# A change to a kernel

A Trainium2 kernel in raw Bass. Each change is traced through the code before it is run; then its result is given, and at the end why.

## The inputs

From the reference program:

~~~python
kernel_name = 'mk_gps_d1_gnn_r8_cc8d86'
~~~

The reference program's inputs, by name, type and shape:

~~~text
x: float32 [1250, 512]
src: int32 [41250]
dst: int32 [41250]
L0_gnn_lin_W: float32 [512, 512]
L0_gnn_lin_b: float32 [512]
L0_gnn_lin_a: float32 [512]
L0_gnn_conv_W1: float32 [2, 512, 512]
L0_gnn_conv_b1: float32 [2, 512]
L0_gnn_conv_a: float32 [2]
L0_gnn_conv_W2: float32 [2, 512, 512]
L0_gnn_conv_b2: float32 [2, 512]
L0_gnn_bn_gamma: float32 [2, 512]
L0_gnn_bn_beta: float32 [2, 512]
L0_mix_w_qkv: float32 [512, 1536]
L0_mix_w_out: float32 [512, 512]
L0_mix_b_out: float32 [512]
L0_mix_ln_scale: float32 [512]
L0_ffn_gfc1_w: float32 [512, 512]
L0_ffn_gfc1_b: float32 [512]
L0_ffn_gfc2_w: float32 [8, 512]
L0_ffn_gfc2_b: float32 [8]
L0_ffn_W1: float32 [256, 512]
L0_ffn_b1: float32 [256]
L0_ffn_W2: float32 [512, 256]
L0_ffn_b2: float32 [512]
L0_ffn_ln_g: float32 [512]
L0_ffn_ln_b: float32 [512]
L0_ffn_tv_W1: float32 [8, 256, 512]
L0_ffn_tv_b1: float32 [8, 256]
L0_ffn_tv_W2: float32 [8, 512, 256]
L0_ffn_tv_b2: float32 [8, 512]
L0_ffn_tv_ln_g: float32 [8, 512]
L0_ffn_tv_ln_b: float32 [8, 512]
~~~

## The kernel

This version passes the check below. Parts that the changes do not touch are left out, as marked.

~~~python
from contextlib import ExitStack
import concourse.bass as bass
from concourse import mybir
F32 = mybir.dt.float32
F16 = mybir.dt.float16
I32 = mybir.dt.int32
ALU = mybir.AluOpType
ACT = mybir.ActivationFunctionType
AX = mybir.AxisListType
N, D, H, F, E, L, EDGES = 1250, 512, 8, 256, 8, 2, 41250
DH = D // H
P = 125
T = N // P
P16 = P // 16 * 16
POOL_NORM = 2
KB = D // 128
FB = F // 128
CH = 2 * P
J = N // CH
COLS = EDGES // P
WIN = 50
NWIN = N // WIN
# ... lines 23 to 36 left out
TURN = {"xn": 0, "mix": HT, "bn": HT + 1, "x2": HT + 1 + 3 * L, "out": 2 * HT + 1 + 3 * L}
# ... lines 38 to 40 left out
COL = {}
for _name, _n in (("lin_b", 4), ("lin_a", 4), ("b1", 8), ("b2", 8), ("gamma", 8), ("beta", 8), ("conv_a", 2),
                  ("gfc1_b", 4), ("ffn_b1", 2), ("tv_b1", 16), ("gfc2_b", 8), ("gfc2_bc", 1)):
    COL[_name] = (sum(n for _, n in COL.values()), _n)
NCOL = sum(n for _, n in COL.values())
WEIGHTS = ["lin", "up0", "k", "q", "v", "out", "down0", "up1", "down1", "gate"]
SLOTS = 3
AT_ONCE = 5
GROUP = 32
GROUPS = 128 // GROUP
SETS = E // GROUPS
S_B, LOW_ROW = 64.0, 32
WINDOWS = {"up0": 4, "k": 6, "v": 10, "mix": 5}
# ... lines 54 to 59 left out
USES = {
    "z": [("qv", 2 * T, "dve", 0), ("ctx", 2, "dve", 1), ("m", KB, "dve", 1)],
    "n": [("mix", T, "dve", 0), ("ffn2", T, "dve", 0)],
    "t": [("lin", 20, "act", 0), ("k", 20, "dve", 0), ("agg0", 20, "act", 0), ("down0", 20, "act", 0),
          ("agg1", 20, "act", 0), ("down1", 20, "act", 0), ("gate", 20, "act", 0), ("ffn1", 10, "act", 0)],
# ... lines 65 to 69 left out
RING = {"z": 4, "n": 2, "t": 4, "x": 2, "y": 2, "u": 4}
BANKS_FROM = {"qv": ("t", "k", (17, 18, 19, 20)), "mix": ("z", "m", (3, 4)), "agg0": ("n", "mix", (0, 0, T - 1, T)),
              "ffn2": ("t", "ffn1", (7, 8)), "up1": ("x", "qt", (T - 1, T, 0, 0)), "rows": ("u", "up1", (T - 1, T)),
              "gnn": ("u", "up1", (T - 3, T - 2))}
def before(family, phase, who=None, high=False):
# ... lines 75 to 97 left out
assert WINDOWS["up0"] == T - UP_LAG and WINDOWS["k"] == (KB * J - 1) // K_EVERY and WINDOWS["v"] == T and WINDOWS["mix"] < T - 3
READER = {"lin": ("t", "lin"), "up0": ("x", "up0"), "k": ("t", "k"), "q": ("z", "qv", QV.index(("q", T - 1)) + 1), "v": ("z", "qv"), "out": ("z", "m"),
          "down0": ("t", "down0"), "up1": ("u", "up1"), "down1": ("t", "down1"), "gate": ("t", "gate")}
def gps_block(nc, dram):
    with ExitStack() as ctx:
# ... lines 103 to 106 left out
        ps = ctx.enter_context(nc.psum_tensor("ps", [128, 8, 512], F32))
        def bank(family, slot):
            if family == "t":
                return ps[:, slot, 0:CH]
            return ps[:, {"z": 0, "n": 2, "x": 4, "y": 6, "u": 4}[family] + slot, :]
# ... lines 112 to 115 left out
        late = sb("late", [128, 2 * T * D + N * T // 2])
# ... lines 117 to 122 left out
        def tr32(r):
            return r[:, 0:KB * N].rearrange("p (k n) -> p k n", k=KB)
        def tr16(r, blocks=KB):
            return r[:, 0:blocks * N].bitcast(F16).rearrange("p (h k n) -> p h k n", h=2, k=blocks)
# ... lines 127 to 131 left out
        q_nat, q_t = nat32(r3), tr16(r1)
        v_nat = nat16(r4)
        mm = r5[:, 0:KB * D].bitcast(F16).rearrange("p (h k n) -> p h k n", h=2, k=KB)
# ... lines 135 to 140 left out
        tv = late[:, 0:2 * E * KB * F].rearrange("p (w e n) -> p w e n", w=2, e=E)
# ... lines 142 to 147 left out
        assert WEIGHTS.index("gate") % SLOTS == 0
# ... lines 149 to 153 left out
        tvrow = ohs[0:E, 2 * KB * CH:2 * KB * CH + 6 * D].bitcast(F32).rearrange("e (r c) -> e r c", r=3)
# ... lines 155 to 157 left out
        g_stack = gate_tile(0, SETS * GROUP).rearrange("p (s i) -> p s i", s=SETS)
        of_group, in_group = gate_tile(128, GROUP), gate_tile(192, GROUPS)
        g_own, g_picked = gate_tile(208, SETS), gate_tile(224, E).rearrange("p (s e) -> p s e", s=SETS)
        b2_ones = ohs[:, OHS - 128:OHS]
        general = ohs[0:P, 0:3 * (P + WK)].rearrange("p (b n) -> p b n", b=3)
        lo_a = r1[0:P, 0:LO_TILES * N // 2].bitcast(F16).rearrange("p (h d) -> p h d", h=LO_TILES)
        lo_b = ohs[0:P, OHS - (T - LO_TILES) * N:].rearrange("p (h d) -> p h d", h=T - LO_TILES)
        ident = sb("ident", [128, 128])
        cols = sb("cols", [128, NCOL])
# ... lines 167 to 184 left out
        stat = sb("stat", [128, KB * J * 6])
# ... lines 186 to 192 left out
        kmax = sb("kmax", [128, KB, J])
        kneg = sb("kneg", [128, KB])
        ksum = sb("ksum", [128, KB])
        krec = sb("krec", [128, KB])
        qmax = sb("qmax", [P, T, H])
        row_sum, row_minus, row_square = (qmax[:, :, h] for h in range(3))
        qsum = sb("qsum", [P, T, H])
        ctx16 = sb("ctx16", [128, 2, KB, 128], F16)
        bias_a, lin_bias = sb("bias_a", [128, 2 * KB]), sb("lin_bias", [128, KB])
        gsum = sb("gsum", [128, KB, J])
# ... lines 203 to 209 stand in the diff
        gfc2 = sb("gfc2", [128, KB, E])
        prep = late[:, 2 * T * D:]
        ints = prep[0:P, 0:2 * COLS].bitcast(I32).rearrange("p (a c) -> p a c", a=2)
        heads_i = prep[0:P, 700:700 + COLS].bitcast(I32)
        heads_lt = prep[0:NWIN, 1100:1100 + COLS]
        iota_i = prep[0:P, 1500:1500 + WK + NWIN].bitcast(I32)
        src_tile = prep[0:P, 2200:2200 + COLS]
        tile_i = prep[0:P, 4100:4100 + COLS].bitcast(I32)
        first = prep[0:NWIN, 2800:2802]
        lin_neg = prep[:, 3000:3000 + KB * CH].rearrange("p (m n) -> p m n", m=KB)
        first_i = prep[0:NWIN, 2802:2803].bitcast(I32)
        def col(name, i=0, n=1):
            return cols[:, COL[name][0] + i:COL[name][0] + i + n]
# ... lines 223 to 226 left out
        full = {f: sem(f"{f}_full") for f in USES}
# ... lines 228 to 246 left out
        g_ready, g_col, g_vec, diag_ready, b1_done, b2_sum, b2_added, b2_split, b2_ready = sems(
            "g_ready", "g_col", "g_vec", "diag_ready", "b1_done", "b2_sum", "b2_added", "b2_split", "b2_ready")
# ... lines 249 to 251 left out
        def wait_full(eng, family, phase, i):
            eng.wait_ge(full[family], before(family, phase) + i + 1)
        def wait_high(eng, family, phase, i):
            eng.wait_ge(high[family], before(family, phase, high=True) + i + 1)
        def wait_done(eng, family, phase, n):
            who = entry(family, phase)[2]
            eng.wait_ge(free[family, who], RING[family] + before(family, phase, who) + n)
        def wait_bank(pe, family, phase, i, slot):
# ... lines 260 to 262 left out
            if names.index(phase):
                last, uses, by, _ = USES[family][names.index(phase) - 1]
                if by != who:
                    pe.wait_ge(free[family, by], before(family, last, by) + uses + slot + 1)
            if phase in BANKS_FROM:
                source, last, uses = BANKS_FROM[phase]
                if uses[slot]:
                    wait_done(pe, source, last, uses[slot])
        def wait_slot(eng, i):
            if i >= SLOTS:
                family, phase, *uses = READER[WEIGHTS[i - SLOTS]]
                eng.wait_ge(full[family], before(family, phase) + (uses[0] if uses else entry(family, phase)[1]))
# ... lines 275 to 285 left out
        def _(sp):
# ... lines 287 to 290 left out
            sp.dma_start(cols[:, :], dram["cols"]).then_inc(got_cols, 16)
# ... lines 292 to 296 left out
            sp.dma_start(gfc2[:, :, :], dram["gfc2"]).then_inc(got_tvrow, 16)
# ... lines 298 to 314 left out
            sp.wait_ge(full["t"], before("t", "gate"))
            grouped = dram["tv"].rearrange("(j i) w e n -> i w j e n", j=GROUPS)
            for w in range(2):
                for e in range(E):
                    own, at = slice(e % GROUPS * GROUP, (e % GROUPS + 1) * GROUP), e // GROUPS * GROUPS
                    sp.dma_start(tv[own, w, at:at + GROUPS, :], grouped[:, w, :, e, :]).then_inc(got_tv, 16)
# ... lines 321 to 327 left out
        def _(pe):
# ... lines 329 to 335 left out
            def window(phase, i):
                w = first_window(phase) + i
                slot = w % 2
                pe.wait_ge(off_ready, w + 1)
                _, at = nc.values_load_multi_w_load_instructions(
                    offsets[0:1, slot, :], engines=[mybir.EngineType.PE], min_val=0, max_val=WK - SPAN,
                    skip_runtime_bounds_check_because="clamped to the window where they are made")
                pe.wait_ge(adj_freed, w + 1)
                nc.tensor.matmul(ps[:, 6 + slot, 0:WK], zeros[:, :], iota_mem[:, 0:WK], start=True, stop=False)
                pe.wait_ge(oh_ready, w + 1)
                for c in range(WC):
                    mm_ = nc.tensor.matmul(ps[:, 6 + slot, bass.ds(at[c], SPAN)], oh_s[:, slot, c, :], oh_d[:, slot, c, :],
                                           start=False, stop=(c == WC - 1))
                mm_.then_inc(adj_full, 1)
            def passes(out, stat_, mov, blocks, start=True, stop=True, ready=None):
                n = 0
                for b in range(blocks):
                    if ready:
                        ready(b)
                    for hs, hm in ((0, 0), (0, 1), (1, 0)):
                        last = nc.tensor.matmul(out, stat_(hs, b), mov(hm, b), start=start and n == 0,
                                                stop=stop and n == 3 * blocks - 1)
                        n += 1
                return last
            def product(phase, i, slot, w, m, mov, chunk):
                wait_bank(pe, "t", phase, i, slot)
                passes(bank("t", slot), lambda h, b: w[:, h, b, m * 128:(m + 1) * 128],
                       lambda h, b: mov[:, h, b, chunk], KB).then_inc(full["t"], 1)
            def product_chunk(phase, w, mov, j, chunk):
                for m in range(KB):
                    product(phase, KB * j + m, m, w, m, mov, chunk)
            def down(layer):
                w = weight(f"down{layer}")
                with pe.Fori(0, BY_CHUNK) as j:
                    pe.wait_ge(tmp_free, KB + KB * J * layer + KB * j + KB)
                    product_chunk(f"down{layer}", w, a_t, j, bass.ts(j, CH))
                if layer:
                    pe.wait_ge(got_tvrow, 32)
                    for r in range(2):
                        wait_bank(pe, "x", "rows", r, r)
                        nc.tensor.matmul(bank("x", r)[0:P, :], ones[0:E, 0:P], tvrow[:, r, :], start=True, stop=True
                                         ).then_inc(full["x"], 1)
                for i, (m, j) in enumerate(DOWN):
# ... lines 379 to 389 stand in the diff
                        ready(i)
                    for c in range(2):
                        wait_bank(pe, "n", phase, 2 * i + c, c)
                        if bias:
                            bias(c)
                        passes(bank("n", c)[0:P, :], lambda h, b: mov[:, h, b, bass.ts(2 * i + c, P)],
                               lambda h, b: w[:, h, b, :], blocks, start=not bias).then_inc(full["n"], 1)
            def up_tile(layer, t):
                def ready(b):
                    if t % 2 == 0:
                        pe.wait_ge(in_low, KB * (J * layer + t // 2) + b + 1)
                family = "xu"[layer]
                slot = t % RING[family]
                wait_bank(pe, family, f"up{layer}", t, slot)
                passes(bank(family, slot)[0:P, :], lambda h, b: in_t[:, h, b, t * P:(t + 1) * P],
                       lambda h, b: weight(f"up{layer}")[:, h, b, :], KB, ready=ready).then_inc(full[family], 1)
            def up_first():
                for t in range(2):
                    wait_bank(pe, "u", "up1", t, t)
                for b in range(KB):
                    pe.wait_ge(in_low, KB * J + b + 1)
                    for t in range(2):
                        for n, (hs, hm) in enumerate(((0, 0), (0, 1), (1, 0))):
                            last = nc.tensor.matmul(bank("u", t)[0:P, :], in_t[:, hs, b, t * P:(t + 1) * P],
                                                    weight("up1")[:, hm, b, :], start=(b == 0 and n == 0),
                                                    stop=(b == KB - 1 and n == 2))
                        if b == KB - 1:
                            last.then_inc(full["u"], 1)
            def flip_tile_to_t(family, phase, src, t):
                wait_bank(pe, family, phase, t, t % 2)
                for m in range(KB):
                    mm_ = nc.tensor.transpose(bank(family, t % 2)[:, m * P:(m + 1) * P],
                                              src[:, t, m * 128:(m + 1) * 128], ident[0:P, 0:P])
                mm_.then_inc(full[family], 1)
            def flip_tile_to_nat(family, phase, src, t, ready=None):
                wait_bank(pe, family, phase, t, t % 2)
                for m in range(KB):
                    if ready:
                        ready(m)
                    mm_ = nc.tensor.transpose(bank(family, t % 2)[0:P, m * 128:(m + 1) * 128],
                                              src[:, m, t * P:(t + 1) * P], ident[:, :])
                mm_.then_inc(full[family], 1)
# ... lines 432 to 445 left out
            for t in range(T):
# ... lines 447 to 451 left out
                if t >= UP_LAG:
                    window("up0", t - UP_LAG)
            wait_weight(pe, "k")
            for j in range(J):
                for m in range(KB):
                    product("k", KB * j + m, m, weight("k"), m, xn_t, slice(j * CH, (j + 1) * CH))
                    done = KB * j + m
                    if done and done % K_EVERY == 0:
                        window("k", done // K_EVERY - 1)
            wait_weight(pe, "q")
            for i, (kind, t) in enumerate(QV):
                if (kind, t) == ("v", 0):
                    wait_weight(pe, "v")
                natural_tile("z", "qv", xn_t, weight(kind), t, i)
# ... lines 466 to 469 left out
                if kind == "v" and t:
                    window("v", t - 1)
            window("v", T - 1)
            wait_done(pe, "z", "qv", 2 * T)
            wait_done(pe, "x", "kn", T)
            for b in range(2):
                wait_bank(pe, "z", "ctx", b, 2 + b)
                for q in range(2):
                    part = slice((2 * b + q) * 128, (2 * b + q + 1) * 128)
                    last = passes(bank("z", 2 + b)[:, q * 128:(q + 1) * 128], lambda h, t: v_nat[:, h, t, part],
                                  lambda h, t: k_nat[:, h, t, part], T)
                last.then_inc(full["z"], 1)
            def flip_q(t):
                pe.wait_ge(q_soft, t + 1)
                flip_tile_to_t("x", "qt", q_nat, t)
            flip_q(0)
            flip_q(1)
            wait_weight(pe, "out")
            for p in range(KB):
                wait_done(pe, "z", "ctx", p // 2 + 1)
                wait_bank(pe, "z", "m", p, p)
                passes(bank("z", p), lambda h, b: ctx16[:, h, p, :], lambda h, b: weight("out")[:, h, p, :], 1
# ... lines 492 to 504 stand in the diff
                    window("mix", t - 1)
                if t == T - 4:
                    pe.wait_ge(chk_ready, 1)
                    nc.tensor.matmul(ps[0:1, 6, 0:2], ones[0:P, 0:1], chk[:, 0:2], start=True, stop=True).then_inc(chk_sum, 1)
            def low_count(h):
                return lo_a[:, h] if h < LO_TILES else lo_b[:, h - LO_TILES]
            def add_tiles(layer, m, tiles, counts, chunk, start=False, stop=False):
                for h in tiles:
                    for p in range(2):
                        last = nc.tensor.matmul(bank("t", m), u_nat[layer][:, p, h, m * 128:(m + 1) * 128], counts(h)[:, chunk],
                                                start=(start and h == 0 and p == 0), stop=(stop and h == tiles[-1] and p == 1))
                return last
            def gather(layer, general):
                def chunk_sums(j, chunk, tiles):
                    for m in range(KB):
# ... lines 520 to 524 left out
                        last.then_inc(full["t"], 1)
# ... lines 526 to 572 left out
            wait_weight(pe, "gate")
# ... lines 574 to 577 left out
            for g in range(HT):
                wait_done(pe, "x", "x2", 2 * g + 2)
                for m in range(KB):
                    product("gate", KB * g + m, m, weight("gate"), m, x2_t, slice(g * CH, (g + 1) * CH))
# ... lines 582 to 585 left out
            pe.wait_ge(g_ready, 1)
            wait_bank(pe, "x", "g", 0, 0)
            nc.tensor.matmul(bank("x", 0)[:, 0:E], ones[:, :], g_part[:, :], start=True, stop=True).then_inc(full["x"], 1)
            wait_bank(pe, "x", "g", 1, 1)
            nc.tensor.matmul(bank("x", 1)[0:E, 0:P], g_part[:, :], ones[:, 0:P], start=True, stop=True).then_inc(full["x"], 1)
            def merge_on_pe(bank_, part):
                for set_ in range(SETS):
                    pe.wait_ge(diag_ready, set_ + 1)
                    for j in range(GROUPS):
                        last = nc.tensor.matmul(bank_[j * GROUP:(j + 1) * GROUP], g_stack[:, set_, :], part(GROUPS * set_ + j),
                                                start=(set_ == 0), stop=(set_ == SETS - 1))
# ... lines 597 to 602 left out
            pe.wait_ge(got_tv, 32 * E)
# ... lines 604 to 606 left out
            for m in range(FB):
# ... lines 608 to 610 left out
                if m == 0:
                    pe.wait_ge(g_vec, 1)
                    nc.tensor.matmul(ps[0:P, 7, :], grow[:, :], tvrow[:, 2, :], start=True, stop=True).then_inc(b2_sum, 1)
# ... lines 614 to 617 left out
            natural("ffn2", hid_t, w2m, blocks=FB, ready=lambda i: pe.wait_ge(tmp_free, KB + 2 * KB * J + J + i + 1),
                    bias=lambda c: nc.tensor.matmul(bank("n", c)[0:P, :], b2_ones[:, 0:P], b2_pair[:, :],
# ... lines 620 to 623 left out
        def _(act):
# ... lines 625 to 641 left out
            def window(phase, i):
                w = first_window(phase) + i
                act.wait_ge(adj_full, w + 3)
                nc.scalar.activation(adj[:, :, w * WIN:(w + 1) * WIN], ps[0:P, 6 + w % 2, 0:WK].rearrange("p (d h) -> p h d", h=T),
                                     ACT.Copy, accum_out=adj_sum[:, w:w + 1]).then_inc(adj_freed, 1)
# ... lines 647 to 651 left out
            def high_tile_nat(family, phase, dst, scale, t, slot):
                wait_full(act, family, phase, t)
                nc.scalar.activation(dst[:, 0, t, :], bank(family, slot)[0:P, :], ACT.Copy, scale=scale
# ... lines 655 to 658 left out
            def high_tile_t(phase, dst, t, scale=1.0):
                wait_full(act, "x", phase, t)
                nc.scalar.activation(dst[:, 0, :, t * P:(t + 1) * P],
                                     bank("x", t % 2)[:, 0:KB * P].rearrange("p (k n) -> p k n", k=KB), ACT.Copy,
# ... lines 663 to 671 left out
            def lin_blocks(j, blocks):
                chunk = slice(j * CH, (j + 1) * CH)
                for m in blocks:
# ... lines 675 to 677 left out
                    nc.scalar.activation(lin_neg[:, m, :], bank("t", m), ACT.Relu, bias=lin_minus[:, m:m + 1], scale=-1 / S_W)
                    nc.scalar.activation(lin_t[:, m, chunk], bank("t", m), ACT.Relu, bias=lin_bias[:, m:m + 1], scale=1 / S_W
# ... lines 680 to 717 left out
            for t in range(T):
# ... lines 719 to 723 left out
                if t > UP_LAG:
                    window("up0", t - UP_LAG - 1)
            window("up0", T - UP_LAG - 1)
            split_weight("q")
            for i in range(WINDOWS["k"]):
                window("k", i)
# ... lines 730 to 732 left out
            for m in range(KB):
                nc.scalar.activation(k_t[:, m, :], k_t[:, m, :], ACT.Exp, bias=kneg[:, m:m + 1],
                                     accum_out=ksum[:, m:m + 1]).then_inc(k_exp, 1)
            for i, (kind, t) in enumerate(QV):
                if kind == "q":
                    if KN_LAG <= t < Q_FIRST:
                        for u in (2 * (t - KN_LAG), 2 * (t - KN_LAG) + 1):
                            high_tile_nat("x", "kn", k_nat, S_K, u, u % 2)
                    wait_done(act, "z", "qv", i + 1)
                    nc.scalar.activation(q_nat[:, t, :], q_nat[:, t, :], ACT.Exp, scale=S_XW).then_inc(q_exp, 1)
                    if t == Q_FIRST - 2:
                        scale_weight("out")
                    if t == Q_FIRST - 1:
                        high_weight("out")
# ... lines 747 to 753 stand in the diff
                wait_full(act, "z", "ctx", b)
                for hh in range(2):
                    part = slice(hh * DH, hh * DH + DH)
                    last = nc.scalar.activation(ctx16[part, 0, 2 * b:2 * b + 2, part],
                                                bank("z", 2 + b)[part, 0:256].rearrange("p (q d) -> p q d", q=2)[:, :, part],
                                                ACT.Copy, scale=1 / (S_X * S_K))
                last.then_inc(high["z"], 1)
            high_tile_t("qt", q_t, 0, S_Q)
            high_tile_t("qt", q_t, 1, S_Q)
            act.wait_ge(k_max, 2)
            for p in range(KB):
                wait_full(act, "z", "m", p)
                nc.scalar.activation(mm[:, 0, p, :], bank("z", p), ACT.Identity, scale=krec[:, p:p + 1]).then_inc(high["z"], 1)
            high_tile_t("qt", q_t, 2, S_Q)
            high_tile_t("qt", q_t, 3, S_Q)
            for t in range(T):
                if t + 4 < T:
                    high_tile_t("qt", q_t, t + 4, S_Q)
                if t < WINDOWS["mix"]:
                    window("mix", t)
# ... lines 774 to 786 left out
            def product_out(layer, j, m):
                wait_full(act, "t", f"agg{layer}", KB * j + m)
                act.wait_ge(tmp_free, KB * (J * layer + j) + m + 1)
                nc.scalar.activation(act_tmp[:, m, :], bank("t", m), ACT.Identity, bias=bias_a[:, KB * layer + m:KB * layer + m + 1],
# ... lines 791 to 800 left out
            def hidden(i):
# ... lines 802 to 804 left out
                for out in (hid_t[:, 0, m, j * CH:(j + 1) * CH], act_tmp[:, i % KB, :]):
                    last = nc.scalar.activation(out, bank("t", i % KB), ACT.Relu, bias=b1m[:, m:m + 1], scale=1 / S_W)
# ... lines 807 to 817 left out
            for layer in range(L):
                for j in range(J):
                    prelu_chunk(layer, j)
                    if layer == 0 and j == 2:
                        deviations(0, T, TURN["mix"])
                    if layer == 0 and j > 2:
                        act.wait_ge(norm_ready, TURN["mix"] + 1)
                        for t in (2 * j - 6, 2 * j - 5):
                            normalize(mix_nat, mix_nat, t)
                def down_out(lo, hi):
                    for i in range(lo, hi):
                        m, j = DOWN[i]
                        wait_full(act, "t", f"down{layer}", i)
                        nc.scalar.activation(gnn_t[:, m, j * CH:(j + 1) * CH], bank("t", i % KB), ACT.Identity,
                                             bias=col("b2", KB * layer + m), scale=1 / (S_W * S_H)).then_inc(free["t", "act"], 1)
                for j in range(BY_CHUNK):
# ... lines 834 to 837 left out
                    if layer and j == 0:
                        scale_weight("gate")
                    if layer and j == 1:
                        high_weight("gate")
# ... lines 842 to 871 left out
            def gate_out(g, lo, hi):
                for m in range(lo, hi):
                    wait_full(act, "t", "gate", KB * g + m)
                    nc.scalar.activation(bank("t", m), bank("t", m), ACT.Relu, bias=col("gfc1_b", m), scale=S_XW,
                                         accum_out=gsum[:, m, g:g + 1]).then_inc(free["t", "act"], 1)
# ... lines 877 to 921 left out
            for u, tiles in enumerate(UNITS):
# ... lines 923 to 926 left out
                for t in tiles:
                    last = nc.scalar.activation(squares[:, t % 2], x2_nat[:, t, :], ACT.Square, bias=row_minus[:, t:t + 1],
                                                accum_out=row_square[:, t:t + 1])
# ... lines 930 to 936 left out
        def _(dve):
            steps = [0]
            def then(ins):
                ins.then_inc(dve_step, 1)
                steps[0] += 1
                dve.wait_ge(dve_step, steps[0])
# ... lines 943 to 948 left out
            def window(phase, i):
                w = first_window(phase) + i
                slot, at = w % 2, column[w]
                dve.wait_ge(adj_full, w + 1)
                nc.vector.tensor_scalar(base[:, slot], heads[:, bass.ds(at, LOADED)], float(WK * w), float(WK * w + WK - SPAN),
                                        ALU.max, ALU.min).then_inc(base_ready, 1)
                nc.vector.tensor_tensor(oh_s[:, slot].rearrange("p c (s r) -> p c s r", r=RUN),
                                        iota_s.unsqueeze(1).to_broadcast([P, WC, 128 // RUN, RUN]),
                                        sources[:, bass.ds(at, WC), :].unsqueeze(2).to_broadcast([P, WC, 128 // RUN, RUN]),
                                        ALU.is_equal)
                dve.wait_ge(base_ready, w + 1)
                nc.vector.tensor_scalar(offsets[0:1, slot, :], base[0:1, slot], float(-WK * w), None, ALU.add
                                        ).then_inc(off_ready, 1)
                nc.vector.tensor_tensor(rel[:, slot], keys[:, bass.ds(at, WC)].unsqueeze(2).to_broadcast([P, WC, T]),
                                        base[:, slot, 0:WC].unsqueeze(2).to_broadcast([P, WC, T]), ALU.subtract).then_inc(rel_ready, 1)
                dve.wait_ge(rel_ready, w + 1)
                nc.vector.tensor_tensor(oh_d[:, slot].rearrange("p c (d h) -> p c d h", h=T),
                                        iota_d.unsqueeze(1).to_broadcast([P, WC, BAND, T]),
                                        rel[:, slot].unsqueeze(2).to_broadcast([P, WC, BAND, T]), ALU.is_equal
                                        ).then_inc(oh_ready, 1)
                if w + 1 < NWIN and (w + 1) % AT_ONCE == 0:
                    first_columns(w + 1)
            def low(out, src, hi, scale=1.0):
                if isinstance(scale, float) and scale == 1.0:
                    return nc.vector.tensor_tensor(out, src, hi, ALU.subtract)
                return nc.vector.scalar_tensor_tensor(out, src, scale, hi, ALU.mult, ALU.subtract)
            def low_tile_nat(family, phase, dst, scale, t, slot):
                wait_high(dve, family, phase, t)
                low(dst[:, 1, t, :], bank(family, slot)[0:P, :], dst[:, 0, t, :], scale).then_inc(free[family, "dve"], 1)
# ... lines 978 to 981 left out
            def normalizer(lo, hi, turn):
                dve.wait_ge(std_ready, turn + 1)
                then(nc.vector.reciprocal(rstd[0:P, lo:hi], std[0:P, lo:hi]))
                nc.vector.scalar_tensor_tensor(shift[0:P, lo:hi], mv[0:P, lo:hi, 0], -1.0, rstd[0:P, lo:hi], ALU.mult,
                                               ALU.mult).then_inc(norm_ready, 1)
# ... lines 987 to 1021 left out
            def lin_chunk(j):
                chunk = slice(j * CH, (j + 1) * CH)
                for m in range(KB):
                    wait_done(dve, "t", "lin", KB * j + m + 1)
                    nc.vector.scalar_tensor_tensor(lin_t[:, m, chunk], lin_neg[:, m, :], lin_minus[:, KB + m:KB + m + 1],
                                                   lin_t[:, m, chunk], ALU.mult, ALU.add).then_inc(lin_out, 1)
# ... lines 1028 to 1043 left out
            nc.vector.tensor_scalar(lin_bias[:, :], col("lin_b", 0, KB), S_X, None, ALU.mult).then_inc(lin_neg_ready, 1)
# ... lines 1045 to 1070 left out
            nc.vector.tensor_scalar(first[:, 1:2], first[:, 1:2], -1.0, 0.0, ALU.add, ALU.max).then_inc(firsts, 1)
            nc.vector.tensor_scalar(tile_i, ints[:, 0, :], 1 / P, -0.496, ALU.mult, ALU.add).then_inc(dve_step, 1)
# ... lines 1073 to 1076 left out
            nc.vector.scalar_tensor_tensor(src_tile, src_tile, float(P), tile_i, ALU.is_ge, ALU.add).then_inc(dve_step, 1)
# ... lines 1078 to 1097 left out
            for j in range(J):
                for m in range(KB):
# ... lines 1100 to 1103 left out
                    nc.vector.tensor_scalar(k_t[:, m, j * CH:(j + 1) * CH], bank("t", m), S_XW, None, ALU.mult, ALU.max,
                                            accum_out=kmax[:, m, j:j + 1]).then_inc(free["t", "dve"], 1)
            wait_done(dve, "t", "k", 20)
            nc.vector.tensor_reduce(kneg[:, :], kmax[:, :, :], AX.X, ALU.max, negate=True).then_inc(k_max, 1)
# ... lines 1108 to 1111 left out
            def q_shift(i, t):
                wait_full(dve, "z", "qv", i)
                q = heads_of(bank("z", i % 4)[0:P, :])
                then(nc.vector.tensor_reduce(qmax[:, t, :], q, AX.X, ALU.max))
                nc.vector.tensor_tensor(heads_of(q_nat[:, t, :]), q, per_head(qmax[:, t, :]), ALU.subtract).then_inc(free["z", "dve"], 1)
            def q_sum(t):
                dve.wait_ge(q_exp, t + 1)
                then(nc.vector.tensor_reduce(qsum[:, t, :], heads_of(q_nat[:, t, :]), AX.X, ALU.add))
                nc.vector.reciprocal(qsum[:, t, :], qsum[:, t, :]).then_inc(q_rec, 1)
            for i, (kind, t) in enumerate(QV):
# ... lines 1122 to 1128 left out
                else:
                    window("v", t)
                    dve.wait_ge(v_high, t + 1)
                    low(v_nat[:, 1, t, :], bank("z", i % 4)[0:P, :], v_nat[:, 0, t, :], 1 / S_W).then_inc(free["z", "dve"], 1)
# ... lines 1133 to 1137 left out
            for b in range(2):
                wait_high(dve, "z", "ctx", b)
                for hh in range(2):
                    part = slice(hh * DH, hh * DH + DH)
                    last = low(ctx16[part, 1, 2 * b:2 * b + 2, part],
                               bank("z", 2 + b)[part, 0:256].rearrange("p (q d) -> p q d", q=2)[:, :, part],
                               ctx16[part, 0, 2 * b:2 * b + 2, part], 1 / (S_X * S_K))
                last.then_inc(free["z", "dve"], 1)
            low_tile_t("qt", q_t, 0, S_Q)
            low_tile_t("qt", q_t, 1, S_Q)
            for p in range(KB):
                wait_high(dve, "z", "m", p)
                low(mm[:, 1, p, :], bank("z", p), mm[:, 0, p, :], krec[:, p:p + 1]).then_inc(free["z", "dve"], 1)
            def add_self(lo, hi):
                for h in range(lo, hi):
                    diagonal = adj[:, h, h * P:(h + 1) * P]
                    last = nc.vector.tensor_tensor(diagonal, diagonal, ident[0:P, 0:P], ALU.add)
                return last
            low_tile_t("qt", q_t, 2, S_Q)
            low_tile_t("qt", q_t, 3, S_Q)
            dve.wait_ge(got_rows, 32)
            for t in range(T):
                if t < WINDOWS["mix"]:
                    window("mix", t)
                wait_full(dve, "n", "mix", t)
                nc.vector.scalar_tensor_tensor(mix_nat[:, t, :], bank("n", t % 2)[0:P, :],
                                               1 / (S_Q * S_M * DH ** 0.5 * N), rows[:, 0, :], ALU.mult, ALU.add
                                               ).then_inc(free["n", "dve"], 1)
                if t + 4 < T:
                    low_tile_t("qt", q_t, t + 4, S_Q)
                if t == T - 5:
                    dve.wait_ge(adj_freed, 2 + NWIN)
                    nc.vector.tensor_reduce(chk[:, 0:1], adj_sum[:, :], AX.X, ALU.add)
                    nc.vector.tensor_scalar(stat[0:P, 64:64 + NWIN], adj_sum[:, :], F16_EXACT, None, ALU.is_ge, ALU.add,
                                            accum_out=chk[:, 1:2]).then_inc(chk_ready, 1)
                if t == T - 2:
                    add_self(0, T).then_inc(self_ready, 1)
                if t == T - 3:
                    dve.wait_ge(chk_sum, 1)
                    then(nc.vector.tensor_copy(chk[0:1, 2:4], ps[0:1, 6, 0:2]))
                    then(nc.vector.scalar_tensor_tensor(chk[0:1, 2:3], chk[0:1, 2:3], float(EDGES), chk[0:1, 3:4], ALU.not_equal,
                                                        ALU.add))
                    nc.vector.tensor_scalar(rare[:, 0:1], chk[0:1, 2:3], 0.0, None, ALU.is_gt).then_inc(rare_ready, 1)
            wait_done(dve, "n", "mix", T)
            dve.wait_ge(rare_ready, 1)
            is_rare = dve.value_load(rare[0:1, 0:1], min_val=0, max_val=1)
            with dve.If(is_rare):
                nc.vector.memset(general[:, 2, :], 0.0).then_inc(g_low, 1)
                nc.vector.memset(rel[:, 0], 0.0).then_inc(g_oh, 1)
                with dve.Fori(0, NWIN) as w:
                    with dve.Fori(0, COLS // 2) as c:
                        dve.wait_ge(g_used, w * (COLS // 2) + c + 1)
                        for b in range(2):
                            e = 2 * c + b
                            nc.vector.tensor_scalar(general[:, b, P:], iota_mem[:, 0:WK], win_key[:, bass.ds(w, 1)],
                                                    keys[:, bass.ds(e, 1)], ALU.add, ALU.is_equal)
# ... lines 1194 to 1203 left out
                for h in range(T):
                    low_ = lo_a[:, h] if h < LO_TILES else lo_b[:, h - LO_TILES]
                    last = nc.vector.tensor_tensor(low_[:, h * P:(h + 1) * P], low_[:, h * P:(h + 1) * P], ident[0:P, 0:P], ALU.add)
# ... lines 1207 to 1209 left out
            def prelu_pair(layer, j, m):
                at = KB * (J * layer + j)
                for q in (m, m + 1):
                    wait_done(dve, "t", f"agg{layer}", KB * j + q + 1)
                    nc.vector.tensor_scalar(negative[:, q, :], act_tmp[:, q, :], 0.0, col("conv_a", layer), ALU.min, ALU.mult
                                            ).then_inc(neg_ready, 1)
                for q in (m, m + 1):
                    dve.wait_ge(neg_ready, at + q + 1)
                    nc.vector.scalar_tensor_tensor(act_tmp[:, q, :], act_tmp[:, q, :], 0.0, negative[:, q, :], ALU.max, ALU.add
                                                   ).then_inc(prelu_out, 1)
            def low_in1(j, lo=0, hi=KB):
                chunk = slice(j * CH, (j + 1) * CH)
                shifted = (negative, act_tmp)[j % 2]
                for m in range(lo, hi):
                    if j > 1:
                        dve.wait_ge(in_low, KB * (J + j - 2) + m + 1)
                    nc.vector.tensor_scalar(shifted[:, m, :], gnn_t[:, m, chunk], bn_scale[:, m:m + 1], bn_shift[:, m:m + 1],
                                            ALU.mult, ALU.add).then_inc(bn_out, 1)
# ... lines 1228 to 1232 left out
            def scaled_chunk(j, lo, hi):
                chunk = slice(j * CH, (j + 1) * CH)
                for m in range(lo, hi):
                    nc.vector.tensor_scalar(gnn_t[:, m, chunk], gnn_t[:, m, chunk], bn_scale[:, m:m + 1], bn_shift[:, m:m + 1],
                                            ALU.mult, ALU.add).then_inc(first_out, 1)
            def ln_rows():
                dve.wait_ge(got_ln, 32)
                then(nc.vector.tensor_scalar(rows[:, 0:2, :], rows[:, 0:2, :], 1 - LN_MERGE * E, None, ALU.mult))
                for r in range(2):
                    wait_full(dve, "x", "rows", r)
                    nc.vector.scalar_tensor_tensor(rows[:, r, :], bank("x", r)[0:P, :], LN_MERGE, rows[:, r, :], ALU.mult, ALU.add
                                                   ).then_inc(free["x", "dve"], 1)
            for layer in range(L):
                for j in range(J):
                    for m in range(0, KB, 2):
                        prelu_pair(layer, j, m)
                        if layer == 0 and j < 2:
                            for t in ((0, 1), (2, 3, 4), (5, 6), (7, 8, 9))[2 * j + m // 2]:
                                last = nc.vector.bn_stats(stat[0:P, 6 * t:6 * t + 6], mix_nat[:, t, :])
                    if layer == 0 and j == 1:
                        then(last)
                        aggregate(0, T)
                    if layer == 0 and j == 2:
                        normalizer(0, T, TURN["mix"])
                bn_stat = stat[:, :].rearrange("p (m j s) -> p m (j s)", m=KB, j=J)
# ... lines 1258 to 1266 left out
                def spread(part):
# ... lines 1268 to 1272 left out
                    then(ins)
# ... lines 1274 to 1276 left out
                def scales(part):
# ... lines 1278 to 1280 left out
                    then(nc.vector.reciprocal(scale, std[:, lo:hi]))
                    then(nc.vector.tensor_tensor(scale, scale, col("gamma", KB * layer + lo, hi - lo), ALU.mult))
                    then(nc.vector.tensor_tensor(shift_, mv[:, lo:hi, 0], scale, ALU.mult))
                    nc.vector.tensor_tensor(shift_, col("beta", KB * layer + lo, hi - lo), shift_, ALU.subtract
# ... lines 1285 to 1305 left out
            def add_gnn(g):
                for t in (2 * g, 2 * g + 1):
                    wait_full(dve, "y", "gnn", t)
                    nc.vector.scalar_tensor_tensor(x[:, t, :], bank("y", t % 2)[0:P, :], 0.0, x[:, t, :], ALU.max, ALU.add
                                                   ).then_inc(free["y", "dve"], 1)
                wait_done(dve, "y", "gnn", 2 * g + 2)
                for t in (2 * g, 2 * g + 1):
                    last = nc.vector.bn_stats(stat[0:P, 6 * t:6 * t + 6], x[:, t, :])
# ... lines 1314 to 1317 left out
                aggregate(2 * g, 2 * g + 2)
                normalizer(2 * g, 2 * g + 2, TURN["x2"] + g)
            add_gnn(0)
            normalizer_of(0)
            for g in range(HT):
                if g + 1 < HT:
                    add_gnn(g + 1)
                for t in (2 * g, 2 * g + 1):
                    low_tile_t("x2", x2_t, t)
                if g + 1 < HT:
# ... lines 1328 to 1348 stand in the diff
                nc.vector.tensor_tensor(total, bank_, total, ALU.add).then_inc(merged, 1)
                dve.wait_ge(merged, n)
            def w1_part(ap, part):
                return ap.rearrange("p (k f) -> p k f", k=KB)[:, :, part * 128:(part + 1) * 128]
            def low_w1(part):
                dve.wait_ge(wm_high, part + 1)
# ... lines 1355 to 1362 stand in the diff
                                         gcol[:, :].unsqueeze(1).to_broadcast([128, FB, E]), ALU.mult))
            then(nc.vector.tensor_reduce(b1m[:, :], scratch, AX.X, ALU.add))
            low_w1(0)
            then(nc.vector.tensor_tensor(b1m[:, :], b1m[:, :], col("ffn_b1", 0, FB), ALU.add))
            nc.vector.tensor_scalar(b1m[:, :], b1m[:, :], S_X, None, ALU.mult).then_inc(b1_done, 1)
            add_pe_part(w1_part(wm32[:, 0, :], 1), ps[:, 4, :].rearrange("p (k f) -> p k f", k=KB), 2)
            low_w1(1)
            dve.wait_ge(b2_sum, 1)
            nc.vector.tensor_tensor(b2_row[0:2 * LOW_ROW, :], ps[0:2 * LOW_ROW, 7, :], b2_row[0:2 * LOW_ROW, :], ALU.add
                                    ).then_inc(b2_added, 1)
# ... lines 1373 to 1381 left out
            def residual(u):
                for t in UNITS[u]:
                    wait_full(dve, "n", "ffn2", t)
                    nc.vector.scalar_tensor_tensor(x2_nat[:, t, :], bank("n", t % 2)[0:P, :], S_XW * S_X, x2_nat[:, t, :],
                                                   ALU.mult, ALU.add, accum_out=row_sum[:, t:t + 1]).then_inc(free["n", "dve"], 1)
            def centre(u):
                dve.wait_ge(minus_ready, u + 1)
                for t in UNITS[u]:
                    nc.vector.scalar_tensor_tensor(centred[:, t, :], x2_nat[:, t, :], row_minus[:, t:t + 1], rows[:, 0, :],
                                                   ALU.add, ALU.mult).then_inc(centre_done, 1)
            def finish_unit(u):
# ... lines 1393 to 1397 left out
                for t in UNITS[u]:
                    if not pool_adds(t):
                        nc.vector.scalar_tensor_tensor(x2_nat[:, t, :], centred[:, t, :], rstd[0:P, t:t + 1], x[:, t, :],
                                                       ALU.mult, ALU.add).then_inc(out_dve, 1)
# ... lines 1402 to 1409 left out
        def _(pool):
            steps = [0]
            def then(ins):
                ins.then_inc(pool_step, 1)
                steps[0] += 1
                pool.wait_ge(pool_step, steps[0])
# ... lines 1416 to 1419 left out
            then(nc.gpsimd.memset(ident[:, :], 0.0))
# ... lines 1421 to 1424 left out
            nc.gpsimd.memset(heads[:, COLS:KEYS], float(T * N))
# ... lines 1426 to 1429 left out
            def normalize(g):
                pool.wait_ge(norm_ready, TURN["xn"] + g + 1)
                for t in (2 * g, 2 * g + 1):
                    nc.gpsimd.tensor_scalar(xn_nat[:, t, :], x[:, t, :], mv[0:P, t, 0:1], rstd[0:P, t:t + 1], ALU.subtract, ALU.mult
# ... lines 1434 to 1452 left out
            def soft_q(lo, hi):
                with pool.Fori(lo, hi) as t_:
                    pool.wait_ge(q_rec, t_ + 1)
                    tile = q_nat[:, bass.ds(t_, 1), :].rearrange("p o (h d) -> p (o h) d", h=H)
                    nc.gpsimd.tensor_tensor(tile, tile, qsum[:, bass.ds(t_, 1), :].rearrange("p o h -> p (o h)").unsqueeze(2)
                                            .to_broadcast([P, H, DH]), ALU.mult).then_inc(q_soft, 1)
            soft_q(0, Q_FIRST)
            pool.wait_ge(oh_ready, first_window("mix"))
# ... lines 1461 to 1469 left out
            def mix_tile(t):
                pool.wait_ge(ln_done, T + t + 1)
                then(nc.gpsimd.tensor_tensor(mix_nat[:, t, :], mix_nat[:, t, :], rows[:, 1, :], ALU.mult))
                nc.gpsimd.tensor_tensor(x[:, t, :], x[:, t, :], mix_nat[:, t, :], ALU.add).then_inc(mixed, 1)
# ... lines 1474 to 1482 left out
            split_weight("gate")
            pool.wait_ge(full["t"], before("t", "gate"))
# ... lines 1485 to 1487 left out
            for t in range(T):
                pool.wait_ge(ln_done, 2 * T + t + 1)
                nc.gpsimd.tensor_tensor(x[:, t, :], x[:, t, :], rows[:, 1, :], ALU.add).then_inc(xb_ready, 1)
# ... lines 1491 to 1499 left out
            nc.gpsimd.tensor_scalar(b2_row[0:2 * LOW_ROW, :], b2_row[0:2 * LOW_ROW, :], S_B, 1.0, ALU.mult, ALU.mult
# ... lines 1501 to 1511 left out
            for k, t in enumerate(u for u in range(T) if pool_adds(u)):
                pool.wait_ge(ln_done, 3 * T + k + 1)
                nc.gpsimd.tensor_tensor(x2_nat[:, t, :], centred[:, t, :], x[:, t, :], ALU.add).then_inc(out_pool, 1)
def kernel(**inputs):
# ... lines 1516 to 1529 left out
    gfc2_b = arr(f + "gfc2_b")
    gfc2_col = np.zeros((128, 1), gfc2_b.dtype)
    gfc2_col[:E, 0] = gfc2_b
    weights = {
        "lin": arr(g + "lin_W").T, "q": qkv[:, 0:D], "k": qkv[:, D:2 * D], "v": qkv[:, 2 * D:], "out": arr(m + "w_out"),
        "up0": arr(g + "conv_W1")[0].T, "up1": arr(g + "conv_W1")[1].T, "down0": arr(g + "conv_W2")[0].T,
        "down1": arr(g + "conv_W2")[1].T, "gate": arr(f + "gfc1_w").T,
# ... lines 1537 to 1541 left out
    arrays["cols"] = np.ascontiguousarray(np.concatenate([
# ... lines 1543 to 1545 left out
        arr(f + "tv_b1").reshape(E, FB, 128).transpose(2, 1, 0).reshape(128, FB * E), spread(gfc2_b, 128), gfc2_col], 1))
# ... lines 1547 to 1549 left out
    arrays["gfc2"] = blocks(arr(f + "gfc2_w").T).reshape(128, KB, E)
# ... lines 1551 to 1559 left out
    return np.ascontiguousarray(result.results[0]["out_0"].transpose(1, 0, 2)).reshape(N, D)
~~~

## The check

Each version is built for the chip and then run in the instruction-level simulator with its race detector on. The run must end, and the outputs must be finite and agree with the reference within bounds. A version can fail by a data race, a semaphore race, a deadlock, NaN or inf, wrong values, a read of memory that it has not written, or a refusal by the build. The simulator fills memory that was never written with NaN and refuses most reads of bytes that still belong to an earlier tile.

## Change 1, to the kernel above

~~~diff
--- before.py
+++ after.py
@@ -203,7 +203,8 @@
         gmean = sb("gmean", [128, KB])
         b2_pair = ctx16[:, 0].rearrange("p k n -> p (k n)")
         b2_high = ctx16[0:2 * LOW_ROW, 1].rearrange("p k n -> p (k n)")
-        g_part, g_terms = stat[:, 64:64 + E], stat[:, 80:80 + E * KB].rearrange("p (e k) -> p e k", e=E)
+        g_part, g_last = stat[:, 64:64 + E], stat[:, 112:112 + E]
+        g_terms = stat[:, 72:72 + E * (KB + 1)].rearrange("p (e k) -> p e k", e=E)
         gcol = sb("gcol", [128, E])
         grow = heads[0:E, 0:P]
         b1m = sb("b1m", [128, FB])
@@ -379,11 +380,11 @@
                     if i >= ENDS:
                         pe.wait_ge(tmp_free, KB + KB * J * layer + KB * j + KB)
                         product(f"down{layer}", i, i % KB, w, m, a_t, slice(j * CH, (j + 1) * CH))
-            def natural_tile(family, phase, mov, w, t, use):
+            def natural_tile(family, phase, mov, w, t, use, ready=None):
                 slot = use % RING[family]
                 wait_bank(pe, family, phase, use, slot)
-                passes(bank(family, slot)[0:P, :], lambda h, b: mov[:, h, b, t * P:(t + 1) * P], lambda h, b: w[:, h, b, :], KB
-                       ).then_inc(full[family], 1)
+                passes(bank(family, slot)[0:P, :], lambda h, b: mov[:, h, b, t * P:(t + 1) * P], lambda h, b: w[:, h, b, :], KB,
+                       ready=ready).then_inc(full[family], 1)
             def natural(phase, mov, w, blocks=KB, ready=None, bias=None):
                 with pe.Fori(0, HT) as i:
                     if ready:
@@ -492,13 +493,12 @@
                        ).then_inc(full["z"], 1)
             flip_q(2)
             flip_q(3)
-            wait_done(pe, "z", "m", KB)
             for t in range(T):
                 wait_done(pe, "x", "qt", t + 1)
                 if t == T - 1:
                     pe.wait_ge(rare_ready, 1)
                     is_rare = pe.value_load(rare[0:1, 0:1], min_val=0, max_val=1)
-                natural_tile("n", "mix", q_t, mm, t, t)
+                natural_tile("n", "mix", q_t, mm, t, t, ready=(lambda b: wait_done(pe, "z", "m", b + 1)) if t == 0 else None)
                 if t + 4 < T:
                     flip_q(t + 4)
                 if 1 <= t <= WINDOWS["mix"]:
@@ -747,7 +747,9 @@
                 else:
                     wait_full(act, "z", "qv", i)
                     nc.scalar.activation(v_nat[:, 0, t, :], bank("z", i % 4)[0:P, :], ACT.Copy, scale=1 / S_W).then_inc(v_high, 1)
-                    window("v", t)
+                    if t:
+                        window("v", t - 1)
+            window("v", T - 1)
             split_weight("down0")
             act.wait_ge(consts, 2)
             for b in range(2):
@@ -1328,21 +1330,26 @@
                     normalizer_of(g + 1)
             then(nc.vector.tensor_reduce(of_group[:, :], ident[:, :].rearrange("p (e i) -> p i e", e=GROUPS), AX.X, ALU.add))
             then(nc.vector.tensor_reduce(in_group[:, :], ident[:, :].rearrange("p (e i) -> p e i", e=GROUPS), AX.X, ALU.add))
-            wait_done(dve, "t", "gate", 20)
-            then(nc.vector.tensor_reduce(gmean[:, :], gsum[:, :, :], AX.X, ALU.add))
-            then(nc.vector.scalar_tensor_tensor(g_terms[:, :, :].rearrange("p e k -> p k e"), gfc2[:, :, :], 1 / N,
+            nc.vector.tensor_scalar(g_last[:, :], gfc2[:, KB - 1, :], 1 / N, None, ALU.mult)
+            nc.vector.tensor_scalar(g_terms[:, :, KB], col("gfc2_b", 0, E), 1 / 128, None, ALU.mult)
+            wait_done(dve, "t", "gate", KB * J - 1)
+            nc.vector.tensor_reduce(gmean[:, 0:KB - 1], gsum[:, 0:KB - 1, :], AX.X, ALU.add)
+            then(nc.vector.tensor_reduce(gmean[:, KB - 1:KB], gsum[:, KB - 1, 0:J - 1], AX.X, ALU.add))
+            then(nc.vector.scalar_tensor_tensor(g_terms[:, :, 0:KB].rearrange("p e k -> p k e"), gfc2[:, :, :], 1 / N,
                                                 gmean[:, :].unsqueeze(2).to_broadcast([128, KB, E]), ALU.mult, ALU.mult))
-            nc.vector.tensor_reduce(g_part[:, :], g_terms[:, :, :], AX.X, ALU.add).then_inc(g_ready, 1)
+            then(nc.vector.tensor_reduce(g_part[:, :], g_terms[:, :, :], AX.X, ALU.add))
+            wait_done(dve, "t", "gate", KB * J)
+            nc.vector.scalar_tensor_tensor(g_part[:, :], g_last[:, :], gsum[:, KB - 1, J - 1:J], g_part[:, :], ALU.mult, ALU.add
+                                           ).then_inc(g_ready, 1)
             wait_full(dve, "x", "g", 0)
-            nc.vector.tensor_tensor(gcol[:, :], bank("x", 0)[:, 0:E], col("gfc2_b", 0, E), ALU.add).then_inc(g_col, 1)
-            dve.wait_ge(g_col, 1)
             for set_ in range(SETS):
-                last = nc.vector.scalar_tensor_tensor(g_picked[:, set_, :], gcol[:, GROUPS * set_:GROUPS * (set_ + 1)], 1.0,
-                                                      in_group[:, :], ALU.mult, ALU.mult, accum_out=g_own[:, set_:set_ + 1])
-            then(last)
-            for set_ in range(SETS):
+                then(nc.vector.scalar_tensor_tensor(g_picked[:, set_, :], bank("x", 0)[:, GROUPS * set_:GROUPS * (set_ + 1)], 1.0,
+                                                    in_group[:, :], ALU.mult, ALU.mult, accum_out=g_own[:, set_:set_ + 1]))
+                if set_ == SETS - 1:
+                    nc.vector.tensor_copy(gcol[:, :], bank("x", 0)[:, 0:E]).then_inc(g_col, 1)
                 nc.vector.tensor_scalar(g_stack[:, set_, :], of_group[:, :], g_own[:, set_:set_ + 1], None, ALU.mult
                                         ).then_inc(diag_ready, 1)
+            dve.wait_ge(g_col, 1)
             dve.wait_ge(got_wm, 16)
             def add_pe_part(total, bank_, n):
                 dve.wait_ge(pe_merged, n)
@@ -1355,8 +1362,7 @@
                 low(w1m[:, 1, :, part * 128:(part + 1) * 128], w1_part(wm32[:, 0, :], part),
                     w1m[:, 0, :, part * 128:(part + 1) * 128], S_W).then_inc(wm_split, 1)
             wait_full(dve, "x", "g", 1)
-            nc.vector.tensor_scalar(grow[:, :], bank("x", 1)[0:E, 0:P], cols[0:E, COL["gfc2_bc"][0]:COL["gfc2_bc"][0] + 1], None,
-                                    ALU.add).then_inc(g_vec, 1)
+            nc.vector.tensor_copy(grow[:, :], bank("x", 1)[0:E, 0:P]).then_inc(g_vec, 1)
             add_pe_part(w1_part(wm32[:, 0, :], 0), ps[:, 6, :].rearrange("p (k f) -> p k f", k=KB), 1)
             scratch = stat[:, 0:FB * E].rearrange("p (f e) -> p f e", f=FB)
             then(nc.vector.tensor_tensor(scratch, col("tv_b1", 0, FB * E).rearrange("p (f e) -> p f e", f=FB),
~~~

### Trace

**1. The diff, hunk by hunk.**
- Hunk 1: `stat` views. `g_part` stays at columns 64:72, `g_terms` moves to 72:112 as [128, 8, 5], and new `g_last` takes 112:120.
- Hunk 2: `natural_tile` gains `ready` and passes it to `passes`.
- Hunk 3: PE drops `wait_done(pe, "z", "m", KB)` before the mix loop. Tile 0 waits per block instead. This touches `mm` and banks 2 and 3.
- Hunk 4: ACT's `window("v", t)` becomes `window("v", t - 1)`, with one more after the loop. This touches banks 6/7, `adj_full`, `adj_freed` and `adj`.
- Hunk 5: the DVE gate mean is split around the last `gsum` column, the bias is folded into `g_terms[:, :, KB]`, the g_own/g_stack loop now reads bank 4, and `gcol` becomes a copy.
- Hunk 6: `grow` becomes a plain copy of bank 5.

**2. Space in `stat`.** KB = 4 and J = 1250/250 = 5, so `stat` has 4·5·6 = 120 columns. E = 8 gives 72 + 8·5 = 112, then 112 + 8 = 120. The views abut without overlap and end exactly at the edge. Printed neighbours: `bn_stats` for t = 0..9 uses 0:60, `scratch` uses 0:16, and the window check's 64:89 belongs to the earlier mix phase. All are DVE accesses, with `then` waits between these phases. `bn_stat` over all 120 columns belongs to the layer loop, before `add_gnn(0)`.

**3. Mix tile 0 without the bulk wait.** Could PE read `mm` block b too early? `passes` calls `ready(b)` before the three matmuls of block b, which use `w[:, h, b, :]` for both halves of that block only. `ready(b)` waits for `free["z","dve"]` to reach 4 + before + b + 1. That increment is on `low(mm[:, 1, p, :], ...)`, which followed `wait_high(dve, "z", "m", p)`, so ACT's `mm[:, 0, p, :]` has also landed. By b = 3 all four blocks are covered, and tiles 1..9 follow on the same queue.

**4. Banks in that overlap.** Mix slot 0 is bank 2, which is z slot 2. `BANKS_FROM["mix"]` gives (3, 4), so slot 0 waits for three m tiles done and slot 1 for four. While tile 0 fills bank 2, DVE or ACT may still read m 3 in bank 3, a different bank. PE's waits for b = 0..2 are met already; b = 3 depends on m 3, issued on PE earlier, and on ACT/DVE work that needs only the first qt tiles. No cycle forms. `q_t` remains guarded by `wait_done(pe, "x", "qt", t + 1)`.

**5. ACT windows in the v phase.** T = 10: trips t = 1..9 run windows 0..8, and the line after the loop runs window 9, so the count is 10 = `WINDOWS["v"]`, in the same order. Does the shift deadlock? PE does tile v_t, then window t−1, which needs `adj_freed >= w + 1`; the final total `2 + NWIN` shows an initial credit of 2, so this means ACT has finished window t−3.
- First trips: at t = 0 ACT copies v_0 and skips the window. At t = 1 it copies v_1, then takes window 0, which PE runs right after tile v_1. PE never needs more from ACT than the credit.
- Middle, t = 5: PE window 4 needs ACT window 2, which ACT does after v_3. DVE's `window("v", 5)` needs PE window 3, issued after tile v_4. DVE's low of v_5 needs v_high 6, and ACT reaches v_5 after its window 3, which PE has issued after v_4.
- Last: PE window 9 needs ACT window 7, done after v_8; DVE window 9 precedes its low of v_9. ACT's trailing window 9 then completes.
Each dependence points backward. Other work inside ACT's q branch is partly left out, but q tiles depend on PE tiles and DVE, neither of which needs a window that ACT now postpones.

**6. New early DVE reads.** `g_last` reads `gfc2` before the gate wait. Who orders the DMA? SP increments `got_tvrow` by 16 for `gfc2`; PE waits for 32 before the "rows" matmuls, and DVE's `ln_rows` waits on `full["x"]` for them. The call to `ln_rows` is not printed, but the x2 flips reuse the x banks that only `ln_rows` frees, and `low_tile_t("x2", ...)` precedes the new lines. Every DMA on `got_tvrow` cannot be listed from the print; the threshold 32 fits the tvrow and `gfc2` loads. `cols` has been in use by DVE since the start.

**7. The split sum.** Gate uses are numbered KB·g + m, so use 19 (the last) writes `gsum[:, 3, 4]`. `wait_done(..., 19)` covers uses 0..18, since ACT is strict FIFO and each activation increments on completion. The reads are `gsum[:, 0:3, :]`, whose last is use 18, and `gsum[:, 3, 0:4]`, whose last is use 15. `gsum[:, 3, 4:5]` is read only after the wait for 20. The Trainium skill warns that a same-engine read-after-write needs a semaphore: the first `gmean` reduce is unincremented, but the second follows on strict FIFO and `then` waits for it. `g_last` and the bias column also precede several `then` waits. The reduced `g_part` has its own `then` before the in-place update.

**8. Values.** Does the bias enter once? Each partition adds gfc2_b/128 and the ones matmul sums 128 partitions, giving gfc2_b in bank 4 on every row and in bank 5 per expert row. Both former adds were removed. The terms are (sum of k parts)/N plus `gfc2[:, 3]`/N · `gsum[:, 3, 4]`, the original sum. The permuted `g_terms[:, :, 0:KB]` is [128, 4, 8], matching `gfc2` and the broadcast.

**9. Bank 4 held longer.** Formerly bank 4 was read before any `diag_ready`; now set 1's multiply and the `gcol` copy come after `diag_ready` = 1. Can PE overwrite bank 4? The merge calls themselves are left out, but `add_pe_part` takes bank 6 at `pe_merged` 1 and bank 4 at 2, so bank 6 is merged first. That merge waits `diag_ready` 2 in its second set, and the increment to 2 is on `g_stack[:, 1]`, issued after both bank-4 reads on DVE's FIFO. PE's write of g 1 goes to bank 5.

**10. Operands and remaining waits.** The new multiply has one PSUM tensor, `in_group` being in SBUF, so the skill's limit of one PSUM input per VectorE instruction holds. `g_own` is awaited by `then` before each `g_stack`. `gcol` is awaited through `g_col` before the b1 product, and `g_vec` is still raised after `grow`.

**11. Weighing.** No fault appears. The riskiest new access is the later bank-4 read, closed by `pe.wait_ge(diag_ready, set_ + 1)` in the bank-6 merge together with the order 1, 2 of `add_pe_part`; the unprinted merge calls are the residual doubt. The forecast is that the version passes.

Verdict before the run: it passes the check (chance of passing: 88 in 100).

### Result

The version passed the check. It also gave the right result on a Trainium2 chip.

## Why change 1 passed

A near version failed with a data race:

~~~text
PsumBankConflict: PSUM bank conflict (core 0): PE WRITE(ps) and the earlier DVE READ(ps) both use PSUM bank 4, partitions 0-31, and nothing orders them: the earlier instruction is DVE instruction #639 and engine PE is only synchronized with DVE instructions through #638.
Prior Instruction I-11071 : DVE TensorCopy out=[dt.float32@gcol_set:[[8, 128], [1, 8]]] in=[dt.float32@ps_set+2048:[[4096, 128], [1, 8]]]  update:S[g_col]++1
[cut]
~~~

From that version to this one:

~~~diff
--- before.py
+++ after.py
@@ -1346,7 +1346,8 @@
                 then(nc.vector.scalar_tensor_tensor(g_picked[:, set_, :], bank("x", 0)[:, GROUPS * set_:GROUPS * (set_ + 1)], 1.0,
                                                     in_group[:, :], ALU.mult, ALU.mult, accum_out=g_own[:, set_:set_ + 1]))
+                if set_ == SETS - 1:
+                    nc.vector.tensor_copy(gcol[:, :], bank("x", 0)[:, 0:E]).then_inc(g_col, 1)
                 nc.vector.tensor_scalar(g_stack[:, set_, :], of_group[:, :], g_own[:, set_:set_ + 1], None, ALU.mult
                                         ).then_inc(diag_ready, 1)
-            nc.vector.tensor_copy(gcol[:, :], bank("x", 0)[:, 0:E]).then_inc(g_col, 1)
             dve.wait_ge(g_col, 1)
             dve.wait_ge(got_wm, 16)
~~~

The closest call is the `gcol` copy, which now reads PSUM bank 4 late. PE's first `merge_on_pe` waits for `diag_ready` at `set_ + 1`; with SETS = 2 the last wait is for 2. That increment sits on the second `g_stack` write, and the copy stands in front of it under `if set_ == SETS - 1:`. The Trainium skill calls VectorE's queue strict FIFO and ties a semaphore update to completion of its instruction, so `diag_ready` = 2 also covers the copy and both `g_picked` reads.

In the near version the copy followed the loop. The message says PE is synchronized with DVE only through #638, while the copy is #639, a read at `ps_set+2048` with `update:S[g_col]++1`. No printed PE wait uses `g_col`. #638 is likely the last `g_stack` write, and the PE write on partitions 0-31 likely the j = 0 slice of the merge into bank 4; the message prints neither. The rule comes from the message, and the skill agrees: any two engines on one bank and quadrant must be ordered.

The merge must fill another bank first, since set 0 waits only for 1. Its calls are left out, but `add_pe_part` takes bank 6 as 1 and bank 4 as 2, and the message's #638 fits that order.

The trace in hindsight. The forecast was right, and step 9 decided it by placing both late bank-4 reads before the increment of `diag_ready` to 2. Recounted: `stat` has 120 columns and the views end at 72, 112 and 120; gate use 18 is the last of `gsum[:, 0:3, :]` and use 15 the last of `gsum[:, 3, 0:4]`; ACT runs ten v windows. Step 9 took the merge order from `add_pe_part`, because the calls are left out; steps 5 and 6 also leaned on left-out ACT, SP and DVE lines. The pass settles the merge-order doubt for this build in the checker, and the separate chip run gave the right result.

To carry over. When a PSUM read is moved past the increments that release another engine, check that the increment that engine waits for before writing that bank sits on the read itself, on a compute instruction or a drain queued after it, or on an instruction that followed a wait for one of these.
